# A change to a kernel

A Trainium2 kernel in raw Bass. Each change is traced through the code before it is run; then its result is given, and at the end why.

## The inputs

From the reference program:

~~~python
kernel_name = 'mk_seq_postln_d1_jaxref_r4_7acbf6'
~~~

The reference program's inputs, by name, type and shape:

~~~text
L0_attn_x: float32 [8, 1024, 256]
L0_attn_norm_w: float32 [256]
L0_attn_W_in: float32 [1024, 256]
L0_attn_conv_w: float32 [512, 1, 4]
L0_attn_conv_b: float32 [512]
L0_attn_W_dt: float32 [512, 512]
L0_attn_b_dt: float32 [512]
L0_attn_W_B: float32 [16, 512]
L0_attn_W_C: float32 [16, 512]
L0_attn_A_log: float32 [512, 16]
L0_attn_D_param: float32 [512]
L0_attn_W_out: float32 [256, 512]
L0_attn_residual_scale: float32 []
L0_ffn_w_router: float32 [256, 8]
L0_ffn_w1: float32 [8, 256, 1024]
L0_ffn_b1: float32 [8, 1024]
L0_ffn_w2: float32 [8, 1024, 256]
L0_ffn_b2: float32 [8, 256]
~~~

## The kernel

This version passes the check below. Parts that the changes do not touch are left out, as marked.

~~~python
import numpy as np
import concourse.bass as bass
from concourse import mybir
from contextlib import ExitStack
F32 = mybir.dt.float32
I32 = mybir.dt.int32
U32 = mybir.dt.uint32
ALU = mybir.AluOpType
ACT = mybir.ActivationFunctionType
AX = mybir.AxisListType
B, L, DM, DI, NS = 8, 1024, 256, 512, 16
E, HF, CAP = 8, 1024, 768
T = 20
NB = 52
LP = NB * T
NC = 2 * NB
NQ = 2 * NC
CH = 704
def ok(j):
    return 0 <= j < NB
class Router:
    def __init__(self, RB, IO):
        self.lg = RB[:, 0:512].rearrange("p (j e) -> p j e", e=8)
        self.p = RB[:, 512:1024].rearrange("p (j e) -> p j e", e=8)
        self.vl = RB[:, 1024:2048].rearrange("p (n j e) -> p n j e", n=2, e=8)
        self.oh = RB[:, 2048:3072].rearrange("p (n j e) -> p n j e", n=2, e=8)
        self.mm = RB[:, 3072:3584].rearrange("p (e j) -> p e j", e=8)
        self.r = RB[:, 3584:3776].rearrange("p (n j) -> p n j", n=3)
        self.pk = RB[:, 3776:3904].rearrange("p (n j) -> p n j", n=2)
        self.ek = RB[:, 3904:4032].rearrange("p (n j) -> p n j", n=2)
        self.io = IO
class Part:
    def __init__(self, rt, lo, hi):
        def tok(t):
            return t[:, 8 * lo:8 * hi]
        self.shape = [128, 8 * (hi - lo), 8]
        self.lg, self.p = tok(rt.lg), tok(rt.p)
        self.top, self.sum = tok(rt.r[:, 0]), tok(rt.r[:, 1])
        self.vl, self.oh = [tok(rt.vl[:, n]) for n in range(2)], [tok(rt.oh[:, n]) for n in range(2)]
        self.pk, self.ek = [tok(rt.pk[:, n]) for n in range(2)], [tok(rt.ek[:, n]) for n in range(2)]
        self.mm = rt.mm.rearrange("p e (b j) -> p j b e", j=8)[:, lo:hi]
        self.io = rt.io.unsqueeze(1).to_broadcast(self.shape)
    def each(self, t):
        return t.unsqueeze(2).to_broadcast(self.shape)
def logits_less_top(eng, t, done, k):
    eng.tensor_reduce(t.top, t.lg, AX.X, ALU.max).then_inc(done, 1)
    eng.wait_ge(done, k + 1)
    eng.tensor_tensor(t.p, t.lg, t.each(t.top), ALU.subtract).then_inc(done, 1)
def probabilities(eng, t, done, k):
    eng.tensor_reduce(t.sum, t.p, AX.X, ALU.add).then_inc(done, 1)
    eng.wait_ge(done, k + 1)
    eng.reciprocal(t.sum, t.sum).then_inc(done, 1)
    eng.wait_ge(done, k + 2)
    eng.tensor_tensor(t.p, t.p, t.each(t.sum), ALU.mult).then_inc(done, 1)
def choice(eng, t, n, done, k):
    eng.wait_ge(done, k)
    eng.tensor_reduce(t.pk[n], t.p, AX.X, ALU.max).then_inc(done, 1)
    eng.wait_ge(done, k + 1)
    eng.tensor_tensor(t.vl[n], t.p, t.each(t.pk[n]), ALU.is_ge).then_inc(done, 1)
    eng.wait_ge(done, k + 2)
    eng.scalar_tensor_tensor(t.vl[n], t.vl[n], -100.0, t.io, ALU.mult, ALU.add).then_inc(done, 1)
    eng.wait_ge(done, k + 3)
    eng.tensor_reduce(t.ek[n], t.vl[n], AX.X, ALU.min).then_inc(done, 1)
    eng.wait_ge(done, k + 4)
    eng.tensor_tensor(t.oh[n], t.vl[n], t.each(t.ek[n]), ALU.is_equal).then_inc(done, 1)
    if n == 0:
        eng.wait_ge(done, k + 5)
        eng.scalar_tensor_tensor(t.p, t.oh[0], -4.0, t.p, ALU.mult, ALU.add).then_inc(done, 1)
def both_choices(eng, t, done, k):
    eng.wait_ge(done, k)
    oh0, oh1 = [t.oh[n].rearrange("p (j b) e -> p j b e", b=8) for n in range(2)]
    eng.tensor_tensor(t.mm, oh0, oh1, ALU.add).then_inc(done, 1)
EARLY = 7
def ssm_phase(nc, d, YA, X2d, LGd, Bd, Cd, RB, IOE):
    ctx = ExitStack()
    with ctx:
        def sb(name, shape, dt=F32):
            return ctx.enter_context(nc.sbuf_tensor(name, shape, dt))
        def sem(name):
            return ctx.enter_context(nc.semaphore(name))
        DA = sb("DA", [128, 4, 8, 4, 16, 11])
        H = sb("H", [128, 3, 4, CH])
        BB = sb("BB", [128, 2, 16, 4, 10])
        CB = sb("CB", [128, 2, 16, 4, 10])
        WIN = RB[:, 0:2048].rearrange("p (k n) -> p k n", k=2)
        WDT = RB[:, 2048:4096].rearrange("p (k n) -> p k n", k=4)
        WBC = sb("WBC", [128, 4, 64])
        WO = sb("WO", [128, 4, 256])
        WR = sb("WR", [128, 2, 8])
        ID = sb("ID", [128, 128])
        MEAN = sb("MEAN", [128, 128])
        CD = sb("CD", [128, 4, 4, 128])
        SM = sb("SM", [128, 96])
        AS = SM[:, 0:64].rearrange("p (a n) -> p a n", a=4)
        CW = SM[:, 64:80].rearrange("p (a k) -> p a k", a=4)
        PV = SM[:, 80:92].rearrange("p (k a) -> p k a", k=3)
        NW = SM[:, 92:94]
        SC = SM[:, 94:96]
        CST = sb("CST", [128, 4])
        XT = sb("XT", [128, 2, 2, 160])
        XN = sb("XN", [128, 2, 2, 160])
        RST = sb("RST", [128, 160])
        XB = sb("XB", [128, 4, 8, 23])
        TA = sb("TA", [128, 4, 8, 20])
        TB = sb("TB", [128, 4, 8, 20])
        XC = sb("XC", [128, 2, 4, 8, 20])
        DX = sb("DX", [128, 2, 4, 8, 21])
        DT = sb("DT", [128, 2, 4, 8, 20])
        SG = sb("SG", [128, 2, 4, 8, 21])
        Z = sb("Z", [128, 4, 8, 20])
        BS = sb("BS", [16, 2, 8, 10])
        CS = sb("CS", [64, 4, 8, 10])
        XR = sb("XR", [80, 2, 256])
        VV = sb("VV", [80, 2, 256])
        BN = sb("BN", [80, 2, 6])
        MVR = sb("MVR", [80, 2, 2])
        NM = sb("NME", [80, 2])
        SD = sb("SD", [80, 2])
        X2T = sb("X2T", [128, 4, 80])
        LGS = sb("LGS", [80, 2, 8])
        SQ = sb("SQ", [128, 4, 64])
        SN = sb("SN", [128, 2, 4])
        HALF = sb("HALF", [128, 4])
        FC = sb("FC", [128, 2, 4])
        CAR = sb("CAR", [128, 4, 64])
        PM = ctx.enter_context(nc.psum_tensor("PM", [128, 2048], F32))
        PAZ = ctx.enter_context(nc.psum_tensor("PAZ", [128, 1024], F32))
        PA, PZ = PAZ[:, 0:512], PAZ[:, 512:1024]
        BOTH = PAZ[:].rearrange("p (m n) -> p m n", m=2)[:, :, 0:320]
        YB = [ctx.enter_context(nc.psum_tensor(f"YB{i}", [128, 512], F32)) for i in range(2)]
        s_small, s_wload, s_pre, s_prea = sem("small"), sem("wload"), sem("pre"), sem("prea")
        s_xt = [sem("xt0"), sem("xt1")]
        s_bd = [sem("bd0"), sem("bd1")]
        s_cd = [sem("cd0"), sem("cd1")]
        s_bb = [sem(f"bb{n}") for n in range(2)]
        s_cb = [sem(f"cb{n}") for n in range(2)]
        s_xr, s_x2d, s_ya, s_lgd = sem("xr"), sem("x2d"), sem("ya"), sem("lgd")
        s_sq, s_ms, s_root, s_rs, s_xb, s_th, s_ex = (
            sem("sq"), sem("ms"), sem("root"), sem("rs"), sem("xb"), sem("th"), sem("ex"))
        s_bcs, s_ln, s_dth, s_tg, s_z64, s_da, s_x2t, s_hsq = (
            sem("bcs"), sem("sp"), sem("dth"), sem("tg"), sem("z64"), sem("da"), sem("x2t"), sem("hsq"))
        s_halo, s_sgh, s_dx, s_dxh, s_hc, s_slot = sem("halo"), sem("sgh"), sem("dx"), sem("dxh"), sem("hc"), sem("slot")
        s_min, s_dt, s_xn, s_pow, s_fac, s_car = (
            sem("min"), sem("dt"), sem("xn"), sem("pow"), sem("fac"), sem("car"))
        s_ve, s_sd, s_x2 = sem("ve"), sem("sd"), sem("x2")
        s_br, s_ssum, s_cv, s_gt, s_dtp = sem("br"), sem("ssum"), sem("cv"), sem("gt"), sem("dtp")
        s_nrm, s_ys, s_op, s_tr, s_lg = sem("nrm"), sem("ys"), sem("op"), sem("tr"), sem("lg")
        s_xc, s_u, s_sg, s_m1, s_ca, s_scan, s_red = (
            sem("xc"), sem("u"), sem("sg"), sem("m1"), sem("ca"), sem("scan"), sem("red"))
        s_z, s_v, s_bn, s_mv, s_lgs = sem("z"), sem("v"), sem("bn"), sem("mv"), sem("lgs")
        s_el, s_er, s_ee = sem("el"), sem("er"), sem("ee")
        early = Part(Router(RB, IOE), 0, EARLY)
        KD = 0.5 / (0.0495 + 1e-8)
        PRE_C, PRE_CV, PRE_W, N_PRE = 9, 27, 29, 35
# ... lines 155 to 161 left out
        W_ALL = 16 * len(loads)
        def cols(c):
            return 11 if c < NC - 1 else 1 + (L - 1) % 10
        def rows(c):
            return min(10, cols(c))
        def decays(c, g):
            return DA[:, c % 4, 4 * g:4 * g + 4].rearrange("p b a n t -> p b (a n t)")[:, :, 0:64 * cols(c)]
        def U(c):
            return PM[:, 320 * (c % 2):320 * (c % 2) + 320].rearrange("p (a b t) -> p a b t", a=4, b=8)
        def DBX(u):
            return PM[:, 640 + CH * (u % 2):640 + CH * (u % 2) + CH]
        def YP(q):
            return YB[q % 2][:, 0:160]
        def NP(q):
            return YB[1 - q % 2][:, 256:384]
        def two(j):
            return 32 * (j // 2 + 1)
        def one(j):
            return 16 * (j // 2 + 1)
        users_pa = [
# ... lines 182 to 186 left out
            (1, s_sg, lambda j: j + 1),
            (-2, s_lgs, lambda j: j + 1),
        ]
        MS, BR0, CV0, DT1, TR, GT1, LG = range(7)
# ... lines 191 to 198 left out
        def wait_free(eng, users, i, k):
            for n in range(1, 3 * len(users)):
                w, m = i + (k - n) // len(users), (k - n) % len(users)
                ahead, done, value = users[m]
                if ok(w + ahead):
                    eng.wait_ge(done, value(w + ahead))
                    return
        def parts(j):
            lo, hi = max(T * j - 10, 0), min(T * j + 10, L)
            cut = min(hi, (lo // 128 + 1) * 128)
            return [(l, h, l - (T * j - 10)) for l, h in ((lo, cut), (cut, hi)) if h > l]
        def lg_done(j):
            return 16 * 8 * sum(len(parts(k)) for k in range(j))
        def lg_out(eng, j):
            eng.wait_ge(s_lgs, j + 1)
            for g in range(2):
                for b in range(4):
                    for l, h, r in parts(j):
                        eng.dma_start(LGd[l % 128:l % 128 + h - l, 8 * (l // 128) + 4 * g + b, :],
                                      LGS[20 * b + r:20 * b + r + h - l, g, :]).then_inc(s_lgd, 16)
        def sync_program(eng):
            eng.dma_start(SM[:], d["small"]).then_inc(s_small, 16)
            eng.dma_start(XT[:, 0], d["xT"][0]).then_inc(s_xt[0], 16)
            eng.dma_start(ID[:], d["ident"]).then_inc(s_small, 16)
            eng.dma_start(IOE, d["consts"][:, 448:456]).then_inc(s_el, 16)
            for i in range(-4, NB + 3):
                for s in range(16):
                    r, u = s // 4, s % 4
                    q = 4 * i + r
# ... lines 228 to 241 left out
                    if u == 1 and 0 <= q + 1 < NQ:
# ... lines 243 to 245 left out
                        if p >= 2:
                            eng.wait_ge(s_hc, 4 * (p - 2) + 4)
                        eng.dma_start(CB[:, p % 2].rearrange("p n b t -> p (n b t)"),
                                      Cd[c, g].rearrange("n e -> (n e)").partition_broadcast(128)
                                      ).then_inc(s_cb[p % 2], 16)
                    if s == 1 and ok(i - 3) and i - 3 < NB - 1:
                        lg_out(eng, i - 3)
                    if s == 1 and i == NB - 1:
                        j = (128 * EARLY - 1 + 10) // T
                        eng.wait_ge(s_lgd, lg_done(j + 1))
                        eng.wait_ge(s_gt, 2 * NB)
                        eng.dma_start(early.lg, LGd[:, 0:8 * EARLY]).then_inc(s_el, 16)
                    if s == 2 and ok(i - 2):
                        j = i - 2
                        eng.wait_ge(s_x2, 2 * (j + 1))
                        for to, done in ((X2d, s_x2d), (YA, s_ya)):
                            for g in range(2):
                                for b in range(4):
                                    r0 = LP * (4 * g + b) + T * j
                                    eng.dma_start(to[r0:r0 + T, :], VV[20 * b:20 * b + 20, g, :]).then_inc(done, 16)
                    if s == 11 and ok(i + 2):
                        j = i + 2
                        q0 = (2 * j) % 4
                        for gg in range(2):
                            eng.wait_ge(s_bcs, 4 * j + 1)
                            eng.dma_start(
                                Bd[2 * j:2 * j + 2, gg].rearrange("c n e -> n c e"),
                                BS[:, :, 4 * gg:4 * gg + 4, :].rearrange("n c b t -> n c (b t)")
                            ).then_inc(s_bd[j % 2], 16)
                            eng.wait_ge(s_bcs, 4 * j + 4)
                            eng.dma_start(
                                Cd[2 * j:2 * j + 2, gg].rearrange("c n e -> n c e"),
                                CS[32:48, q0:q0 + 2, 4 * gg:4 * gg + 4, :].rearrange("n c b t -> n c (b t)")
                            ).then_inc(s_cd[j % 2], 16)
                    if s == 14 and ok(i):
                        if i > 0:
                            eng.wait_ge(s_v, i)
                        for g in range(2):
                            for b in range(4):
                                eng.dma_start(XR[20 * b:20 * b + 20, g, :],
                                              d["xp"][4 * g + b, T * i:T * i + T, :]).then_inc(s_xr, 16)
            eng.wait_ge(s_x2d, 128 * NB)
            eng.wait_ge(s_ya, 128 * NB)
            for n in range(2):
                eng.wait_ge(s_bd[n], two(NB - 2 + n))
                eng.wait_ge(s_cd[n], two(NB - 2 + n))
        def scalar_program(eng):
            for dst, src in loads:
                eng.dma_start(dst, src).then_inc(s_wload, 16)
            eng.wait_ge(s_small, 32)
            eng.activation(AS, AS, ACT.Tanh, scale=0.5 / (5.0 + 1e-8)).then_inc(s_prea, 1)
            eng.wait_ge(s_prea, 1)
# ... lines 298 to 300 left out
            DUE = [0, 3, 3, 10, 12, 18, 19, 27, 35, 41, 43, 50, 56, 56, 58, 64, 64]
            def exp_a(j, n):
                c = 2 * j + n // 2
                v = decays(c, n % 2).rearrange("p b (a t) -> p b a t", t=cols(c))[:, :, :, 1:cols(c)]
                eng.activation(v, v, ACT.Exp, scale=16.0).then_inc(s_da, 1)
            def last_tanh(n0, n1):
                j, c = NB - 1, NC - 1
                k = cols(c)
                for n in range(n0, n1):
                    a, m = n // 16, n % 16
                    eng.activation(
                        DA[:, c % 4].rearrange("p b a n t -> p b (a n t)")[:, :, 0:64 * k].rearrange(
                            "p b (a n t) -> p b a n t", a=4, n=16)[:, :, a, m, 1:k],
                        DT[:, j % 2, a, :, 10:9 + k], ACT.Tanh, scale=AS[:, a, m:m + 1]).then_inc(s_z64, 1)
            for i in range(-4, NB + 3):
                for s in range(16):
                    q = 4 * i + s // 4
# ... lines 318 to 332 left out
                    if s == 1 and ok(i + 3):
# ... lines 334 to 337 left out
                        if j > 0:
                            eng.wait_ge(s_xn, j)
                        eng.activation(RST[:], PA[:, 320:480], ACT.Copy).then_inc(s_ms, 1)
                    if s == 1 and ok(i + 2):
                        j = i + 2
# ... lines 343 to 347 left out
                    if s == 5 and ok(i + 2):
# ... lines 349 to 352 left out
                        eng.activation(TB[:].rearrange("p (m a) b t -> p m (a b t)", m=2), BOTH, ACT.Tanh).then_inc(s_th, 1)
                    if s in (1, 3, 5) and 0 < i < NB - 1:
                        exp_a(i, (s + 1) // 2)
                    if i == 0 and s == 1:
                        exp_a(0, 3)
                    if i == NB - 1 and s < 8:
                        if s == 1:
                            exp_a(i, 1)
                        last_tanh(8 * s, 8 * s + 8)
                        if s == 7:
                            eng.wait_ge(s_z64, 64 * (NB + 1))
                            exp_a(i, 2)
                            exp_a(i, 3)
                    if s == 9 and ok(i + 2):
                        j = i + 2
                        if j > 0:
                            eng.wait_ge(s_dt, j)
                        for n, (p, m) in enumerate(((PA, 1), (PZ, 0))):
                            eng.wait_ge(s_dtp, 2 * j + n + 1)
                            for a in range(2):
# ... lines 373 to 390 left out
                    if s == 11 and ok(i - 2):
                        j = i - 2
                        eng.wait_ge(s_tr, j + 1)
                        if j > 0:
                            eng.wait_ge(s_lg, j)
                        eng.activation(X2T[:].rearrange("p a b -> p (a b)"), PA[:, 0:320],
                                       ACT.Copy).then_inc(s_x2t, 1)
                    if s == 12:
# ... lines 399 to 421 left out
                    if ok(i + 1):
                        j = i + 1
                        c0 = (2 * j) % 4
                        for n in range(DUE[s], DUE[s + 1]):
                            a, m = n // 16, n % 16
                            if n == 0:
# ... lines 428 to 430 left out
                                if j >= 2:
                                    eng.wait_ge(s_scan, 16 * (j - 1))
                            k0, k1 = int(j == 0), 2 - int(j == NB - 1)
                            eng.activation(
                                DA[:, c0 + k0:c0 + k1, :, a, m, 1:11].rearrange("p c b t -> p b c t"),
                                DT[:, j % 2, a].rearrange("p b (c t) -> p b c t", c=2)[:, :, k0:k1], ACT.Tanh,
                                scale=AS[:, a, m:m + 1]).then_inc(s_z64, 1)
                    if s == 15 and ok(i + 1):
                        eng.wait_ge(s_z64, 64 * (i + 2))
                        exp_a(i + 1, 0 if i >= 0 else 2)
                    if s == 6 and i == NB:
                        eng.wait_ge(s_er, 2)
                        eng.activation(early.p, early.p, ACT.Exp).then_inc(s_ee, 1)
            lg_out(eng, NB - 1)
            eng.wait_ge(s_lgd, lg_done(NB))
        def vector_program(eng):
            eng.memset(MEAN[:], 1.0 / 256).then_inc(s_pre, 1)
            eng.memset(HALF[:], -0.5).then_inc(s_pre, 1)
            for col, val in enumerate((1e-6, 1e-5, -0.0505 * KD, 1.0)):
                eng.memset(CST[:, col:col + 1], val).then_inc(s_pre, 1)
            eng.memset(CS[:], 0.0).then_inc(s_pre, 1)
            eng.memset(XB[:, :, :, 0:3], 0.0).then_inc(s_pre, 1)
            eng.memset(SG[:, 0, :, :, 0:1], 0.0).then_inc(s_pre, 1)
            eng.wait_ge(s_small, 32)
# ... lines 455 to 472 left out
            def vw(t):
                return t.rearrange("p a b t -> p b a t")
            def dt_x(c):
                j, t = c // 2, slice(10 * (c % 2), 10 * (c % 2) + 10)
                eng.wait_ge(s_dt, j + 1)
                eng.wait_ge(s_xc, j + 1)
                if c >= 2:
                    eng.wait_ge(s_m1, 8 * (c - 1))
                eng.tensor_tensor(U(c), DT[:, j % 2, :, :, t], XC[:, j % 2, :, :, t], ALU.mult).then_inc(s_u, 1)
                if c == 0:
                    eng.wait_ge(s_u, 1)
                    eng.memset(U(0).rearrange("p a b t -> p (a b) t")[:, :, 0:9], 0.0).then_inc(s_u, 1)
            def mult(q, u):
                c, g = q // 2, q % 2
                if u == 0:
                    eng.wait_ge(s_bb[q % 2], one(q))
                    eng.wait_ge(s_u, c + 2)
                if 4 * q + u >= 2:
                    eng.wait_ge(s_scan, 4 * q + u - 1)
                k = cols(c)
                eng.tensor_tensor(
                    DBX(u)[:, 0:64 * k].rearrange("p (a n t) -> p a n t", a=4, n=16)[:, :, :, 1:k],
                    U(c)[:, :, 4 * g + u, 0:k - 1].unsqueeze(2).to_broadcast([128, 4, 16, k - 1]),
                    BB[:, q % 2, :, u, 0:k - 1].unsqueeze(1).to_broadcast([128, 4, 16, k - 1]), ALU.mult).then_inc(s_m1, 1)
            def carry(q, u):
                k = cols(q // 2)
                o = PM[:, 640:640 + 2 * CH].rearrange("p (u n) -> p u n", u=2)[:, :, 0:64 * k].rearrange(
                    "p u (a t) -> p u a t", t=k)[:, :, :, 0]
                if 4 * q + u >= 2:
                    eng.wait_ge(s_scan, 4 * q + u)
                if q < 2:
                    eng.memset(o, 0.0).then_inc(s_ca, 1)
                else:
                    if u == 0:
                        eng.wait_ge(s_car, q - 1)
                    eng.tensor_copy(o, CAR[:, u:u + 2]).then_inc(s_ca, 1)
# ... lines 509 to 522 left out
            def norm_sum(q):
                eng.wait_ge(s_nrm, q + 1)
                if q >= 2:
                    eng.wait_ge(s_pow, q - 1)
                eng.tensor_reduce(SN[:, q % 2], NP(q).rearrange("p (u a) -> p u a", u=4), AX.X,
                                  ALU.add).then_inc(s_red, 1)
# ... lines 529 to 541 left out
            for i in range(-4, NB + 3):
                live = ok(i)
                for s in range(16):
# ... lines 545 to 568 left out
                    if u == 0 and 0 <= q - 3 < NQ:
                        z_out(q - 3)
                    if s == 6 and i == NB:
                        eng.wait_ge(s_el, 32)
                        eng.wait_ge(s_dtp, 2 * NB)
                        logits_less_top(eng, early, s_er, 0)
                        eng.wait_ge(s_ee, 1)
                        probabilities(eng, early, s_er, 2)
                    if s == 9 and i == NB:
                        choice(eng, early, 0, s_er, 5)
                    if s == 14 and i == NB:
                        choice(eng, early, 1, s_er, 11)
                        both_choices(eng, early, s_er, 16)
                    if s == 13 and ok(i - 1):
                        j = i - 1
                        eng.wait_ge(s_op, j + 1)
                        eng.wait_ge(s_xr, 128 * (j + 1))
                        if j > 0:
                            eng.wait_ge(s_x2d, 128 * j)
                            eng.wait_ge(s_ya, 128 * j)
                            eng.wait_ge(s_tr, j)
                        eng.scalar_tensor_tensor(
                            VV[:].rearrange("p a b -> p (a b)"), XR[:].rearrange("p a b -> p (a b)"), 2.0,
                            PZ[0:80, :], ALU.mult, ALU.add).then_inc(s_v, 1)
                        eng.wait_ge(s_v, j + 1)
                        for g in range(2):
                            eng.bn_stats(BN[:, g], VV[:, g]).then_inc(s_bn, 1)
                        eng.wait_ge(s_bn, 2 * (j + 1))
                        if j > 0:
# ... lines 598 to 603 left out
                        if j >= 2:
                            eng.wait_ge(s_z, 4 * (j - 1))
                        eng.scalar_tensor_tensor(
                            SG[:, j % 2, :, :, 1:21].rearrange("p (m a) b t -> p m (a b) t", m=2),
                            TB[:].rearrange("p (m a) b t -> p m (a b) t", m=2), 1.0,
                            BOTH.rearrange("p m (n t) -> p m n t", t=20), ALU.add, ALU.mult).then_inc(s_sg, 1)
                    if s == 15 and ok(i - 2):
                        j = i - 2
                        eng.wait_ge(s_lg, j + 1)
                        if j > 0:
                            eng.wait_ge(s_lgd, lg_done(j))
                        eng.tensor_copy(LGS[:].rearrange("p a b -> p (a b)"), PA[0:80, 320:336]).then_inc(s_lgs, 1)
        def gpsimd_program(eng):
            eng.wait_ge(s_pre, PRE_CV)
            for i in range(-4, NB + 3):
                live = ok(i)
                for s in range(16):
                    r, u = s // 4, s % 4
                    q = 4 * i + r
                    if s == 5 and ok(i + 1):
                        j = i + 1
# ... lines 625 to 636 left out
                    if s == 14 and ok(i - 1):
# ... lines 638 to 644 left out
                        for g in range(2):
                            eng.tensor_scalar(VV[:, g], VV[:, g], NM[:, g:g + 1], SD[:, g:g + 1],
                                              ALU.add, ALU.mult).then_inc(s_x2, 1)
                    if s == 10 and ok(i + 2):
# ... lines 649 to 675 left out
                    if s == 14 and ok(i + 3):
# ... lines 677 to 680 left out
                        eng.tensor_tensor(XN[:, j % 2], XT[:, j % 2], RST[:].unsqueeze(1).to_broadcast([128, 2, 160]),
                                          ALU.mult).then_inc(s_xn, 1)
                    if i == NB - 2 and s == 0:
                        k = cols(NC - 1)
                        eng.memset(DA[:, (NC - 1) % 4].rearrange("p b a n t -> p b (a n t)")[:, :, 0:64 * k].rearrange(
# ... lines 686 to 694 left out
        def tensor_program(eng):
# ... lines 696 to 717 left out
            def project(j, c0, p):
                for a in range(2):
                    for k in range(2):
                        mm = eng.matmul(p[:, 160 * a:160 * a + 160], WIN[:, k, c0 + 128 * a:c0 + 128 * a + 128],
                                        XN[:, j % 2, k], start=k == 0, stop=k == 1)
                return mm
            def conv(j, m, p):
                eng.matmul(p[:, 0:320].rearrange("p (a n) -> p a n", a=2), ID[:],
                           PV[:, 0, 2 * m:2 * m + 2].unsqueeze(2).to_broadcast([128, 2, 160]), start=True, stop=False)
                for a in range(2):
                    for k in range(4):
                        mm = eng.matmul(p[:, 160 * a:160 * a + 160].rearrange("p (b t) -> p b t", b=8),
                                        CD[:, k, 2 * m + a], XB[:, 2 * m + a, :, k:k + 20],
                                        start=False, stop=a == 1 and k == 3)
                return mm
            def dt_proj(j, m, p):
                for a in range(2):
                    c = 256 * m + 128 * a
                    for k in range(4):
                        mm = eng.matmul(p[:, 160 * a:160 * a + 160], WDT[:, k, c:c + 128],
                                        XC[:, j % 2, k].rearrange("p b t -> p (b t)"), start=k == 0, stop=k == 3)
                return mm
            eng.wait_ge(s_pre, PRE_C)
            for i in range(-4, NB + 3):
                if i == 0:
                    eng.wait_ge(s_pre, N_PRE)
                for s in range(16):
# ... lines 745 to 758 left out
                    if s == 0 and ok(i + 3):
# ... lines 760 to 762 left out
                        for a in range(2):
                            mm = eng.matmul(PA[:, 320:480], MEAN[:], TB[:, a].rearrange("p b t -> p (b t)"),
                                            start=a == 0, stop=a == 1)
                        mm.then_inc(s_ssum, 1)
                    if s == 0 and ok(i + 2):
# ... lines 768 to 771 left out
                        if not ok(i + 3):
                            wait_free(eng, users_pa, i, BR0)
                        project(j, 0, PA).then_inc(s_br, 1)
                        wait_free(eng, users_pz, i, BR1)
                        project(j, 256, PZ).then_inc(s_br, 1)
# ... lines 777 to 780 left out
                    if s == 3 and ok(i + 2):
                        j = i + 2
                        wait_free(eng, users_pa, i, CV0)
                        conv(j, 0, PA).then_inc(s_cv, 1)
                    if s == 6 and ok(i + 2):
                        j = i + 2
                        eng.wait_ge(s_xc, j + 1)
                        dt_proj(j, 1, PA).then_inc(s_dtp, 1)
                    if s == 7 and ok(i + 2):
                        j = i + 2
# ... lines 791 to 795 left out
                    if s == 9 and ok(i - 2):
# ... lines 797 to 799 left out
                        for g in range(2):
                            for a in range(2):
                                mm = eng.transpose(PA[:, 80 * (2 * g + a):80 * (2 * g + a) + 80],
                                                   VV[:, g, 128 * a:128 * a + 128], ID[0:80, 0:80])
                        mm.then_inc(s_tr, 1)
                    if s == 10 and ok(i - 1):
# ... lines 806 to 814 left out
                    if s == 12 and ok(i - 2):
# ... lines 816 to 818 left out
                        for g in range(2):
                            for a in range(2):
                                mm = eng.matmul(PA[0:80, 320 + 8 * g:328 + 8 * g], X2T[:, 2 * g + a, :], WR[:, a, :],
                                                start=a == 0, stop=a == 1)
                        mm.then_inc(s_lg, 1)
                    if s == 12 and ok(i + 1):
                        j = i + 1
                        if not ok(i - 2):
                            wait_free(eng, users_pa, i, GT1)
                        project(j, 512, PA).then_inc(s_gt, 1)
                    if s == 13 and ok(i + 1):
                        j = i + 1
# ... lines 831 to 834 left out
            def _(eng):
                sync_program(eng)
            @block.scalar
            def _(eng):
                scalar_program(eng)
            @block.vector
            def _(eng):
                vector_program(eng)
            @block.gpsimd
            def _(eng):
                gpsimd_program(eng)
            @block.tensor
            def _(eng):
                tensor_program(eng)
def moe_phase(nc, d, YA, X2d, LGd, out, RB):
    ctx = ExitStack()
    with ctx:
        def sb(name, shape, dt=F32):
            return ctx.enter_context(nc.sbuf_tensor(name, shape, dt))
        def sem(name):
            return ctx.enter_context(nc.semaphore("m_" + name))
# ... lines 856 to 859 left out
        XR = sb("XRE", [128, 2, 6, 256])
        XT = sb("XTE", [128, 2, 2, 768])
        HT = sb("HT", [128, 8, 768])
        YS = sb("YS", [128, 3, 2, 256])
        LO = sb("LO", [128, 2, 2, 8, 128])
        HI = sb("HI", [128, 2, 64, 96])
        GT = sb("GT", [128, 2, 48])
        MC = sb("MC", [128, 456])
        ID, TRI, IOL, TK, IO = MC[:, 0:128], MC[:, 128:256], MC[:, 256:384], MC[:, 384:448], MC[:, 448:456]
        ONE = sb("ONE2", [128, 128])
        MK = sb("MK", [128, 8, 64])
        CI = sb("CI", [128, 8, 64])
        POS = sb("POS", [128, 64, 8])
        rt = Router(RB, IO)
        VL, OH, MM, R, PK, EK = rt.vl, rt.oh, rt.mm, rt.r, rt.pk, rt.ek
        late = Part(rt, EARLY, 8)
        BK, DR, SL, LW, GA = [sb(n, [128, 2, 64]) for n in ("BK", "DR", "SL", "LW", "GA")]
        IX = sb("IX", [128, 3, 2, 64], I32)
        IG = sb("IG", [128, 2, 48], I32)
        BN = sb("BN2", [128, 4, 8, 6])
        MV = sb("MV2", [128, 4, 8, 2])
        SD = sb("SD2", [128, 8, 8])
        NM = sb("NM", [128, 8, 8])
        HALF = sb("HALF2", [128, 8])
        PB = [ctx.enter_context(nc.psum_tensor(f"PE{i}", [128, 512], F32)) for i in range(8)]
        s_ld, s_lg, s_bl, s_rt, s_ra, s_rp, s_gi = (
            sem("ld"), sem("lg"), sem("bl"), sem("rt"), sem("ra"), sem("rp"), sem("gi"))
        s_iol, s_lo = sem("iol"), sem("lo")
        s_eq, s_row, s_gate = [[sem(f"{k}{n}") for n in range(2)] for k in ("eq", "row", "gate")]
        s_wl = [sem("wl0"), sem("wl1")]
        s_xe = [[sem(f"xe{n}{c}") for c in range(3)] for n in range(2)]
        s_xt, s_xtc, s_h, s_hr, s_hv = sem("xt"), sem("xtc"), sem("h"), sem("hr"), sem("hv")
        s_y, s_ys, s_yg = sem("y"), sem("ys"), sem("yg")
        s_yo = [sem(f"yo{n}") for n in range(3)]
        s_xf = [sem(f"xf{n}") for n in range(B)]
        s_bn, s_mv, s_va, s_nm, s_x3a, s_x3p, s_x3v, s_out = (
            sem("bn"), sem("mv"), sem("va"), sem("nm"), sem("x3a"), sem("x3p"), sem("x3v"), sem("out"))
        RT_P, RT_MM, RT_G, RT_IX = 6, 21, 37, 42
        XRW = X2d
        XF = HI[:].rearrange("p a b c -> p (a b c)").rearrange("p (k j n) -> p k j n", k=6, j=8)
        YF = HT[:].rearrange("p a b -> p (a b)").rearrange("p (k j n) -> p k j n", k=3, j=8)
        YB = YA.rearrange("(b r) n -> b r n", b=B)
        GP = PB[1][:, 0:96]
        IOP = PB[7][:, 0:128]
        def rows(b):
            return XF[:, b] if b < 6 else YF[:, b - 6]
        def bank(n):
            return PB[(2 + n) % 8]
        def evacuated(n):
            if n < 3:
                return s_xtc, n + 1
            e, k = (n - 3) // 22, (n - 3) % 22
            if k < 16:
                return (s_hr, s_hv)[k % 2], 8 * e + k // 2 + 1
            if k < 19:
                return s_xtc, 3 * (e + 1) + k - 15
            return s_ys, 3 * e + k - 18
        def hidden(e, m, h):
            return 3 + 22 * e + 2 * m + h
        def turned(e, c):
            return c if e == 0 else 22 * e - 3 + c
        def result(e, c):
            return 22 * (e + 1) + c
        def shares(b):
            return (6, 7) if b < B - 1 else (4, 6)
        def sync_program(eng):
            eng.dma_start(late.lg, LGd[:, 8 * EARLY:64]).then_inc(s_lg, 16)
            for n in range(3):
                eng.wait_ge(s_yo[n], 32 * E)
            eng.wait_ge(s_y, 3 * E)
            for b in range(B):
                eng.dma_start(rows(b), YB[b, 10:10 + L, :].rearrange("(p j) n -> p j n", p=128)).then_inc(s_xf[b], 16)
            for b in range(B):
                o = out[L * b:L * b + L, :].rearrange("(p j) n -> p j n", p=128)
                ja, jp = shares(b)
                eng.wait_ge(s_x3a, 6 * b + ja)
                eng.dma_start(o[:, 0:ja], rows(b)[:, 0:ja]).then_inc(s_out, 16)
                eng.wait_ge(s_x3p, b + jp - ja)
                eng.wait_ge(s_x3v, b + 8 - jp)
                eng.dma_start(o[:, ja:8], rows(b)[:, ja:8]).then_inc(s_out, 16)
            eng.wait_ge(s_out, 32 * B)
# ... lines 941 to 947 left out
            def load_w(e):
                if e >= E:
                    return
                if e >= 2:
                    eng.wait_ge(s_h, 16 * (e - 1))
                eng.dma_start(W1[:, e % 2], d["w1"][e].rearrange("(a p) n -> p a n", p=128)).then_inc(s_wl[e % 2], 16)
                if e >= 2:
                    eng.wait_ge(s_y, 3 * (e - 1))
                eng.dma_start(W2[:, e % 2], d["w2"][e].rearrange("(a p) n -> p a n", p=128)).then_inc(s_wl[e % 2], 16)
# ... lines 957 to 1056 left out
            def turn(e):
                if e >= E:
                    return
                if e >= 2:
                    eng.wait_ge(s_h, 16 * (e - 1))
                for c in range(3):
                    eng.wait_ge(s_xt, 3 * e + c + 1)
                    eng.tensor_copy(XT[:, e % 2, :, 256 * c:256 * c + 256],
                                    bank(turned(e, c))[:].rearrange("p (a n) -> p a n", a=2)).then_inc(s_xtc, 1)
# ... lines 1066 to 1081 left out
            def normed(b):
                eng.wait_ge(s_nm, b + 1)
                for j in range(shares(b)[1], 8):
                    eng.tensor_scalar(rows(b)[:, j], rows(b)[:, j], SD[:, b, j:j + 1], NM[:, b, j:j + 1],
                                      ALU.mult, ALU.add).then_inc(s_x3v, 1)
# ... lines 1087 to 1099 left out
        def gpsimd_program(eng):
            eng.wait_ge(s_rt, RT_G)
            eng.wait_ge(s_ld, 16)
            for c in range(8):
                j = slice(8 * c, 8 * c + 8)
                eng.wait_ge(s_eq[1], c + 1)
                eng.tensor_tensor(HI[:, 1, j, 0:48], HI[:, 1, j, 48:96], TK[:, j].unsqueeze(2).to_broadcast([128, 8, 48]),
                                  ALU.mult).then_inc(s_row[1], 1)
                for n in (1, 0):
                    eng.wait_ge(s_row[n], c + 1 if n else 8 * (c + 1))
                    eng.tensor_tensor(HI[:, n, j, 48:96], HI[:, n, j, 48:96],
                                      GA[:, n, j].unsqueeze(2).to_broadcast([128, 8, 48]), ALU.mult).then_inc(s_gate[n], 1)
            def load_e(e):
                if e >= E:
                    return
                if e >= 2:
                    eng.wait_ge(s_xt, 3 * (e - 1))
                for c in range(6):
                    eng.indirect_dma_start(
                        out=XR[:, e % 2, c], out_offset=None, in_=XRW,
                        in_offset=bass.IndirectOffsetOnAxis(ap=IG[:, 0, 6 * e + c:6 * e + c + 1].bitcast(U32), axis=0),
                        bounds_check=B * LP - 1, oob_is_err=False).then_inc(s_xe[e % 2][c // 2], 16)
            eng.wait_ge(s_rt, RT_IX)
            load_e(0)
            load_e(1)
            for e in range(E):
                load_e(e + 2)
                for c in range(3):
                    i = 3 * e + c
                    for h in range(2):
                        eng.wait_ge(s_yg, 2 * i + h + 1)
                        if c == 0 and h == 0 and e > 0:
                            for n in range(3):
                                eng.wait_ge(s_yo[n], 32 * e)
                        eng.indirect_dma_start(
                            out=YA, out_offset=bass.IndirectOffsetOnAxis(
                                ap=IG[:, 1, 2 * i + h:2 * i + h + 1].bitcast(U32), axis=0),
                            in_=YS[:, i % 3, h], in_offset=None, bounds_check=B * LP - 1, oob_is_err=False,
                            compute_op=ALU.add).then_inc(s_yo[i % 3], 16)
            for b in range(B):
                x = rows(b)
                eng.wait_ge(s_mv, 8 * (b + 1))
                eng.tensor_scalar(SD[:, b], MV[:, b % 4, :, 1], 1.0, 1e-5, ALU.mult, ALU.add).then_inc(s_va, 1)
                eng.tensor_scalar(NM[:, b], MV[:, b % 4, :, 0], -1.0, 0.0, ALU.mult, ALU.add).then_inc(s_va, 1)
                eng.wait_ge(s_va, 3 * b + 2)
                eng.tensor_tensor(SD[:, b], SD[:, b], HALF[:], ALU.pow).then_inc(s_va, 1)
                eng.wait_ge(s_va, 3 * b + 3)
                eng.tensor_tensor(NM[:, b], NM[:, b], SD[:, b], ALU.mult).then_inc(s_nm, 1)
                eng.wait_ge(s_nm, b + 1)
                for j in range(*shares(b)):
                    eng.tensor_scalar(x[:, j], x[:, j], SD[:, b, j:j + 1], NM[:, b, j:j + 1],
                                      ALU.mult, ALU.add).then_inc(s_x3p, 1)
# ... lines 1152 to 1209 left out
            def _(eng):
                sync_program(eng)
            @block.scalar
            def _(eng):
                scalar_program(eng)
            @block.vector
            def _(eng):
                vector_program(eng)
            @block.gpsimd
            def _(eng):
                gpsimd_program(eng)
            @block.tensor
            def _(eng):
                tensor_program(eng)
def build(nc, d, out):
    YA = nc.dram_tensor("YA", [B * LP, DM], F32, kind="Internal").ap()
    X2d = nc.dram_tensor("X2d", [B * LP, DM], F32, kind="Internal").ap()
    LGd = nc.dram_tensor("LGd", [128, 8 * B, E], F32, kind="Internal").ap()
    Bd = nc.dram_tensor("Bd", [NC, 2, NS, 40], F32, kind="Internal").ap()
    Cd = nc.dram_tensor("Cd", [NC, 2, NS, 40], F32, kind="Internal").ap()
    with ExitStack() as ctx:
        RB = ctx.enter_context(nc.sbuf_tensor("RB", [128, 4096], F32))
        IOE = ctx.enter_context(nc.sbuf_tensor("IOE", [128, 8], F32))
        ssm_phase(nc, d, YA, X2d, LGd, Bd, Cd, RB[:], IOE[:])
        moe_phase(nc, d, YA, X2d, LGd, out, RB[:])
def kernel(**inputs):
# ... lines 1236 to 1239 left out
    xp = np.zeros((B, LP + 1, DM), np.float32)
# ... lines 1241 to 1266 left out
    for n, v in arrays.items():
        v = np.ascontiguousarray(v)
        feed[f"in_{n}"] = v
        d[n] = nc.dram_tensor(f"in_{n}", v.shape, mybir.dt.from_np(v.dtype), kind="ExternalInput").ap()
    out = nc.dram_tensor("out_y", [B * L, DM], F32, kind="ExternalOutput").ap()
# ... lines 1272 to 1275 left out
~~~

## The check

Each version is built for the chip and then run in the instruction-level simulator with its race detector on. The run must end, and the outputs must be finite and agree with the reference within bounds. A version can fail by a data race, a semaphore race, a deadlock, NaN or inf, wrong values, a read of memory that it has not written, or a refusal by the build. The simulator fills memory that was never written with NaN and refuses most reads of bytes that still belong to an earlier tile. The race detector takes semaphore waits and drains, with what follows from them, as order. Queue order serves between TensorE's matmuls and transposes, except in the row-tile case below; on another engine it does not order a compute instruction's write after an earlier compute instruction's read, whatever the distance. It also counts as data races, when nothing orders them, two engines on one PSUM bank and 32-partition quadrant, reads included; two matmuls from different row tiles of one tiling mode into one bank and quadrant; and two Pool instructions in which different Q7 cores both read or both write the same 16 partitions, the cores being counted from each operand's start partition. A wait on an engine's compute instruction covers its earlier compute instructions. Most reads of SBUF or PSUM bytes last written under another tensor's name are refused, padding included.

## Change 1, to the kernel above

~~~diff
--- before.py
+++ after.py
@@ -117,7 +117,7 @@
         NM = sb("NME", [80, 2])
         SD = sb("SD", [80, 2])
         X2T = sb("X2T", [128, 4, 80])
-        LGS = sb("LGS", [80, 2, 8])
+        LGS = sb("LGS", [80, 2, 2, 8])
         SQ = sb("SQ", [128, 4, 64])
         SN = sb("SN", [128, 2, 4])
         HALF = sb("HALF", [128, 4])
@@ -208,14 +208,13 @@
             cut = min(hi, (lo // 128 + 1) * 128)
             return [(l, h, l - (T * j - 10)) for l, h in ((lo, cut), (cut, hi)) if h > l]
         def lg_done(j):
-            return 16 * 8 * sum(len(parts(k)) for k in range(j))
+            return 16 * 4 * sum(len(parts(k)) for k in range(j))
         def lg_out(eng, j):
             eng.wait_ge(s_lgs, j + 1)
-            for g in range(2):
-                for b in range(4):
-                    for l, h, r in parts(j):
-                        eng.dma_start(LGd[l % 128:l % 128 + h - l, 8 * (l // 128) + 4 * g + b, :],
-                                      LGS[20 * b + r:20 * b + r + h - l, g, :]).then_inc(s_lgd, 16)
+            for b in range(4):
+                for l, h, r in parts(j):
+                    eng.dma_start(LGd[l % 128:l % 128 + h - l, 8 * (l // 128) + b:8 * (l // 128) + b + 5:4, :],
+                                  LGS[20 * b + r:20 * b + r + h - l, j % 2]).then_inc(s_lgd, 16)
         def sync_program(eng):
             eng.dma_start(SM[:], d["small"]).then_inc(s_small, 16)
             eng.dma_start(XT[:, 0], d["xT"][0]).then_inc(s_xt[0], 16)
@@ -259,10 +258,9 @@
                         j = i - 2
                         eng.wait_ge(s_x2, 2 * (j + 1))
                         for to, done in ((X2d, s_x2d), (YA, s_ya)):
-                            for g in range(2):
-                                for b in range(4):
-                                    r0 = LP * (4 * g + b) + T * j
-                                    eng.dma_start(to[r0:r0 + T, :], VV[20 * b:20 * b + 20, g, :]).then_inc(done, 16)
+                            for b in range(4):
+                                eng.dma_start(to.rearrange("(g b r) n -> b r g n", g=2, b=4)[b, T * j:T * j + T],
+                                              VV[20 * b:20 * b + 20]).then_inc(done, 16)
                     if s == 11 and ok(i + 2):
                         j = i + 2
                         q0 = (2 * j) % 4
@@ -280,12 +278,12 @@
                     if s == 14 and ok(i):
                         if i > 0:
                             eng.wait_ge(s_v, i)
-                        for g in range(2):
-                            for b in range(4):
-                                eng.dma_start(XR[20 * b:20 * b + 20, g, :],
-                                              d["xp"][4 * g + b, T * i:T * i + T, :]).then_inc(s_xr, 16)
-            eng.wait_ge(s_x2d, 128 * NB)
-            eng.wait_ge(s_ya, 128 * NB)
+                        for b in range(4):
+                            eng.dma_start(XR[20 * b:20 * b + 20],
+                                          d["xp"].rearrange("(g b) r n -> b r g n", g=2)[b, T * i:T * i + T]
+                                          ).then_inc(s_xr, 16)
+            eng.wait_ge(s_x2d, 64 * NB)
+            eng.wait_ge(s_ya, 64 * NB)
             for n in range(2):
                 eng.wait_ge(s_bd[n], two(NB - 2 + n))
                 eng.wait_ge(s_cd[n], two(NB - 2 + n))
@@ -582,10 +580,10 @@
                     if s == 13 and ok(i - 1):
                         j = i - 1
                         eng.wait_ge(s_op, j + 1)
-                        eng.wait_ge(s_xr, 128 * (j + 1))
+                        eng.wait_ge(s_xr, 64 * (j + 1))
                         if j > 0:
-                            eng.wait_ge(s_x2d, 128 * j)
-                            eng.wait_ge(s_ya, 128 * j)
+                            eng.wait_ge(s_x2d, 64 * j)
+                            eng.wait_ge(s_ya, 64 * j)
                             eng.wait_ge(s_tr, j)
                         eng.scalar_tensor_tensor(
                             VV[:].rearrange("p a b -> p (a b)"), XR[:].rearrange("p a b -> p (a b)"), 2.0,
@@ -610,9 +608,9 @@
                     if s == 15 and ok(i - 2):
                         j = i - 2
                         eng.wait_ge(s_lg, j + 1)
-                        if j > 0:
-                            eng.wait_ge(s_lgd, lg_done(j))
-                        eng.tensor_copy(LGS[:].rearrange("p a b -> p (a b)"), PA[0:80, 320:336]).then_inc(s_lgs, 1)
+                        if j > 1:
+                            eng.wait_ge(s_lgd, lg_done(j - 1))
+                        eng.tensor_copy(LGS[:, j % 2].rearrange("p a b -> p (a b)"), PA[0:80, 320:336]).then_inc(s_lgs, 1)
         def gpsimd_program(eng):
             eng.wait_ge(s_pre, PRE_CV)
             for i in range(-4, NB + 3):
~~~

### Trace

**Step 1. The hunks.**
- Hunk 1: `LGS` grows from `[80, 2, 8]` to `[80, 2, 2, 8]`, adding a slot dimension.
- Hunk 2: `lg_done` counts 4 DMAs per part instead of 8. `lg_out` issues one DMA per batch row and part, with g folded into the access pattern, from slot `j % 2`. Semaphore `s_lgd`.
- Hunk 3: the stores of `VV` to `X2d` and `YA` become 4 DMAs each. Semaphores `s_x2d`, `s_ya`.
- Hunk 4: the loads of `XR` become 4 DMAs, on `s_xr`. The final waits on `s_x2d` and `s_ya` become `64 * NB`.
- Hunk 5: the VectorE waits before `VV` is rewritten go from 128 to 64 per trip.
- Hunk 6: the VectorE copy into `LGS[:, j % 2]` waits `lg_done(j - 1)` for j > 1, instead of `lg_done(j)` for j > 0.

**Step 2. Shapes of the merged logits DMA.** Does the step slice stay inside `LGd`, which is `[128, 64, 8]`? The slice is `8 * (l // 128) + b : ... + b + 5 : 4`, which gives two columns, b and b+4. For l // 128 = 7 and b = 3 it is 59:64:4, so columns 59 and 63. The destination is `[h-l, 2, 8]`. The source `LGS[20*b+r : ..., j % 2]` is `[h-l, 2, 8]` with partitions in dim 0 only. For j = 0, lo = 0, hi = 10, r = 10: one part, partitions 20b+10 to 20b+19. For j = 6, lo = 110, hi = 130, cut = 128: parts (110, 128, 0) and (128, 130, 18). For j = 51, lo = 1010, hi = 1024: one part. Column 4g+b takes slot element g, as before. The addresses are right.

**Step 3. Shapes of the `VV` and `XR` DMAs.** `to.rearrange("(g b r) n -> b r g n", g=2, b=4)` on 8320 rows gives r = 1040 = LP. Row index is 4160g + 1040b + r, which equals `LP * (4 * g + b) + T * j` at r = T·j. The slice is `[20, 2, 256]`, as is `VV[20 * b:20 * b + 20]`. `d["xp"]` as `(g b) r n -> b r g n` indexes batch 4g+b at rows 20i to 20i+19, again `[20, 2, 256]`. Partitions stay in dim 0 and rows are contiguous 1 KiB runs. These hold.

**Step 4. Counts on `s_xr`, `s_x2d`, `s_ya`.** Four DMAs of 16 make 64 per trip. Can trips mix? `XR` of trip j is issued after `s_v >= j`, and the VectorE instruction that makes `s_v` reach j had waited `s_xr >= 64 * j`; so trip j-1's loads had all landed. For `VV`, the stores of trip j follow `s_x2 >= 2 * (j + 1)`, which depends on the VectorE writing `VV` for trip j after `wait_ge(s_x2d, 64 * j)` and the `s_ya` twin. At j = 1 that is 64, with only trip 0 issued; at j = 25 it is 1600, with trips 0 to 24 issued; at the end 64 · 52 = 3328. Only one trip is ever in flight, so the counts are exact.

**Step 5. Counts on `s_lgd` before the change.** The old copy of trip j waited `lg_done(j)`, all the DMAs of trips 0 to j-1. The DMAs of trip j need `s_lgs >= j + 1`, so they could not start before those had finished. One trip in flight, one meaning for each value.

**Step 6. Counts on `s_lgd` after the change.** The copy of trip j now runs:
```
if j > 1:
    eng.wait_ge(s_lgd, lg_done(j - 1))
```
It needs the DMAs of trips 0 to j-2. May trip j-1's DMAs already be running? They wait `s_lgs >= j`, which the copy of trip j-1 provides. With i = j + 2, `lg_out(eng, j - 1)` is issued by the sync queue at s == 1, and the copy of j stands at s == 15 of the same i.

By hand: copy 0 and copy 1 have no `s_lgd` wait. The sync queue issues trip 0's four DMAs at i = 3, s = 1, and trip 1's four at i = 4, s = 1. Copy 2, at i = 4, s = 15, waits `s_lgd >= lg_done(1) = 64`. Eight DMAs can be in flight, worth 128. The value 64 can be reached by, for instance, three of trip 0 and one of trip 1, or by partial engine counts of both.

**Step 7. Does anything else order trip 0's DMAs before trip 1's?** Between the two `lg_out` calls the printed sync lines wait on `s_x2`, `s_bcs`, `s_v`, `s_hc`, none of which depends on `s_lgd`. The only other readers of `s_lgd` are the sync wait at i == NB-1 and the scalar's closing wait, both much later. Queue position does not help: the Trainium skill's DMA page says completion is not FIFO per issuing engine, and that two DMAs in flight sharing one semaphore let a wait for the first pass on the second's increments; it asks for one semaphore per in-flight slot. Some sync lines are left out (228 to 241, 243 to 245); they cannot be judged, but no printed line gives the order. So the wait has ambiguous increments.

**Step 8. Middle and last trips.** At j = 25 copy 25 waits `lg_done(24)`, while trips 23 and 24 can both be in flight; the same ambiguity recurs. Memory behind it: copy j overwrites slot `j % 2` while a DMA of trip j-2 may still read it. The sync wait `lg_done(46)` at i = 51 stands after `lg_out(48)` has been issued; trips 46 to 48 can contribute to it, so it no longer proves that trip 45's rows are in `LGd` before `early.lg` is loaded. The scalar's `lg_done(NB)` is the full total and stays exact.

**Step 9. Other places.** The `LGS` copy is a VectorE read of PSUM `PA[0:80, 320:336]` into 16 contiguous fp32, legal. Its growth is 64 bytes per partition. `users_pa` still uses `s_lgs` at j + 1, one increment per copy. No deadlock appears: the new wait is weaker than the old one.

**Step 10. Weighing.** The merged DMAs and the 64-counts hold. The second `LGS` slot shares the single `s_lgd`, so from j = 2 on a wait can be met by increments of either of two unordered trips. This is met on the semaphore first; the slot overwrite and the `LGd` read are the data races that follow from it. The forecast is a semaphore race on `s_lgd`.

Verdict before the run: it fails with a semaphore race (chance of passing: 5 in 100).

### Result

The version failed with a semaphore race.

~~~text
SemaphoreRace: DVE (I-10212) waits for semaphore $117 lgd >= 64, which can be met by SP (I-213) (incremented it to 16), SP (I-214) (incremented it to 32), SP (I-215) (incremented it to 48), SP (I-216) (incremented it to 64) and also by SP (I-266) (incremented it to 80), SP (I-267) (incremented it to 96), SP (I-268) (incremented it to 112), SP (I-269) (incremented it to 128): on hardware the wait may pass after either.
~~~

## Trying a fix

Step 6 found this: DVE I-10212 is copy 2, waiting `s_lgd >= 64`; SP I-213 to I-216 are trip 0's four DMAs and I-266 to I-269 trip 1's. Step 8's sync wait shares the slip. Each `LGS` slot needs its own semaphore and count.

~~~diff
--- before.py
+++ after.py
@@ -135,5 +135,5 @@
         s_bb = [sem(f"bb{n}") for n in range(2)]
         s_cb = [sem(f"cb{n}") for n in range(2)]
-        s_xr, s_x2d, s_ya, s_lgd = sem("xr"), sem("x2d"), sem("ya"), sem("lgd")
+        s_xr, s_x2d, s_ya, s_lgd = sem("xr"), sem("x2d"), sem("ya"), [sem("lgd0"), sem("lgd1")]
         s_sq, s_ms, s_root, s_rs, s_xb, s_th, s_ex = (
             sem("sq"), sem("ms"), sem("root"), sem("rs"), sem("xb"), sem("th"), sem("ex"))
@@ -209,5 +209,5 @@
             return [(l, h, l - (T * j - 10)) for l, h in ((lo, cut), (cut, hi)) if h > l]
         def lg_done(j):
-            return 16 * 4 * sum(len(parts(k)) for k in range(j))
+            return 16 * 4 * sum(len(parts(k)) for k in range(j % 2, j + 1, 2))
         def lg_out(eng, j):
             eng.wait_ge(s_lgs, j + 1)
@@ -215,5 +215,5 @@
                 for l, h, r in parts(j):
                     eng.dma_start(LGd[l % 128:l % 128 + h - l, 8 * (l // 128) + b:8 * (l // 128) + b + 5:4, :],
-                                  LGS[20 * b + r:20 * b + r + h - l, j % 2]).then_inc(s_lgd, 16)
+                                  LGS[20 * b + r:20 * b + r + h - l, j % 2]).then_inc(s_lgd[j % 2], 16)
         def sync_program(eng):
             eng.dma_start(SM[:], d["small"]).then_inc(s_small, 16)
@@ -252,5 +252,6 @@
                     if s == 1 and i == NB - 1:
                         j = (128 * EARLY - 1 + 10) // T
-                        eng.wait_ge(s_lgd, lg_done(j + 1))
+                        for n in range(2):
+                            eng.wait_ge(s_lgd[(j - n) % 2], lg_done(j - n))
                         eng.wait_ge(s_gt, 2 * NB)
                         eng.dma_start(early.lg, LGd[:, 0:8 * EARLY]).then_inc(s_el, 16)
@@ -441,5 +442,6 @@
                         eng.activation(early.p, early.p, ACT.Exp).then_inc(s_ee, 1)
             lg_out(eng, NB - 1)
-            eng.wait_ge(s_lgd, lg_done(NB))
+            for n in range(2):
+                eng.wait_ge(s_lgd[n], lg_done(NB - 2 + n))
         def vector_program(eng):
             eng.memset(MEAN[:], 1.0 / 256).then_inc(s_pre, 1)
@@ -610,5 +612,5 @@
                         eng.wait_ge(s_lg, j + 1)
                         if j > 1:
-                            eng.wait_ge(s_lgd, lg_done(j - 1))
+                            eng.wait_ge(s_lgd[j % 2], lg_done(j - 2))
                         eng.tensor_copy(LGS[:, j % 2].rearrange("p a b -> p (a b)"), PA[0:80, 320:336]).then_inc(s_lgs, 1)
         def gpsimd_program(eng):
~~~

Trip j's DMAs follow copy j, which waits for trip j-2 on the same semaphore, so each count has one meaning. The sync wait takes trips 44 and 45; trips 46 to 48 increment only after the counts of their parity. The closing wait takes trips 50 and 51. One more semaphore is used, and left-out lines might name `s_lgd` or rest on order the older, stricter wait gave. These risks look small. Chance of passing: 88 in 100.

The patched version passed the check.

The run confirms that one semaphore per `LGS` slot removes the reported race; the patched version was not run on a chip. It cures the fault and gives up neither the merged DMAs nor the two-trip overlap. The changed sync wait before `early.lg` is loaded was not tested alone. Its line had to change because `s_lgd` is now a list, but by the code the patch makes the wait itself redundant: `lg_out(eng, 48)` before it waits for copy 48, and copies 46 and 47, earlier in the same VectorE queue, waited for trips 44 and 45.

## Why change 1 failed

The deciding rule comes from the message and the Trainium skill's DMA page: in-flight DMAs that share a semaphore can satisfy a wait with each other's engine increments, observed on trn2 as stale reads. A chip could thus overwrite a slot still being read, or load `early.lg` too soon (not run). Before the change, every copy after the first waited for all earlier stores.

The trace in hindsight. The forecast before the first run was right, and steps 6 and 7 decided it. Step 8 is false in one place: "trips 46 to 48 can contribute to it". Copy 47 waits `lg_done(46)`, the very count that the sync wait asks for, before trip 47's stores can start, and copy 48 waits `lg_done(47)`. So only trip 46 can fill in for trip 45 in that count; the conclusion that trip 45 is unproven still stands. Step 7 could not judge the left-out sync lines; the result settles that nothing there orders trips 0 and 1. The patched version lacks the early `early.lg` load and the slot overwrite, neither of which a run reported.

To carry over. When a buffer gains a second slot and its reuse wait is relaxed by one trip, check whether both slots' DMAs still count on one semaphore. If the other slot's increments are ordered neither after the wait nor after the increments that it counts, give each in-flight slot its own semaphore, and recount every other wait on it.
